# Rescheduled tail of the cross-attention and routed-FFN kernel: last-batch values bank, engine split and closing order on every compute engine

A Trainium2 kernel in raw Bass, reviewed for correctness before it was run.

## The reference

~~~python
import numpy as np
import jax
import jax.numpy as jnp
def _softmax(x, axis=-1):
    return jax.nn.softmax(x, axis=axis)
def _gelu(x):
    return jax.nn.gelu(x, approximate=True)
def _silu(x):
    return jax.nn.silu(x)
def _sigmoid(x):
    return jax.nn.sigmoid(x)
def _layernorm(x, axis=-1, eps=1e-05):
    m = jnp.mean(x, axis=axis, keepdims=True)
    v = jnp.var(x, axis=axis, keepdims=True)
    return (x - m) / jnp.sqrt(v + eps)
def _scatter_add(tgt, idx, src, axis=0):
    return tgt.at[idx].add(src)
def _segment_sum(src, seg, n):
    return jax.ops.segment_sum(src, seg, n)
kernel_name = 'mk_xattn_ffn_d1_seqx_r4_ac5f2b'
def setup_inputs(seed: int=0):
    np.random.seed(seed)
    _w = jnp.asarray
    def _rec_inputs():
        import jax
        import jax.numpy as jnp
        _rk = jax.random.key(seed)
        x = -0.0002928 + 1 * jax.random.normal(jax.random.fold_in(_rk, 1), (128, 128, 256), jnp.float32)
        _lenS = 128 - jax.random.randint(jax.random.fold_in(_rk, 7), (128,), 0, max(1, 128 // 4) + 1, jnp.int32)
        _lenS2 = 128 - jax.random.randint(jax.random.fold_in(_rk, 8), (128,), 0, max(1, 128 // 4) + 1, jnp.int32)
        _ctx_1024P = jax.random.normal(jax.random.fold_in(_rk, 11), (128, 16, 256), jnp.float32)
        _ctx_1024c = jax.random.dirichlet(jax.random.fold_in(_rk, 511), 0.3 * jnp.ones((16,), jnp.float32), (128, 128))
        _ctx_1024t = jnp.einsum('bsk,bkd->bsd', _ctx_1024c, _ctx_1024P)
        _ctx_1024t = _ctx_1024t * jax.lax.rsqrt(jnp.mean(jnp.square(_ctx_1024t)) + 1e-12) * 0.953939
        ctx_1024 = -1.39393e-06 + 0.999914 * (_ctx_1024t + 0.3 * jax.random.normal(jax.random.fold_in(_rk, 611), (128, 128, 256), jnp.float32))
        return (x, ctx_1024)
    x, ctx_1024 = _rec_inputs()
    def _L0_xattn_setup():
        import jax, jax.numpy as jnp
        import numpy as np
        import math
        B, T, E, H = (2, 512, 256, 16)
        D = E // H
        key = jax.random.key(seed)
        ks = jax.random.split(key, 8)
        s = 1.0 / math.sqrt(E)
        return {'input': jax.random.normal(ks[0], (B, T, E), jnp.float32), 'encoded_features': jax.random.normal(ks[1], (B, T, E), jnp.float32), 'Wq': jax.random.normal(ks[2], (E, E), jnp.float32) * s, 'bq': jnp.zeros((E,), jnp.float32), 'Wkv': jax.random.normal(ks[3], (E, 2 * E), jnp.float32) * s, 'bkv': jnp.zeros((2 * E,), jnp.float32), 'Wo': jax.random.normal(ks[4], (E, E), jnp.float32) * s, 'bo': jnp.zeros((E,), jnp.float32)}
    _L0_xattn_all = _L0_xattn_setup()
    _L0_xattn_in = {k: v for k, v in _L0_xattn_all.items() if k in ('Wq', 'bq', 'Wkv', 'bkv', 'Wo', 'bo')}
    del _L0_xattn_all
    def _L0_ffn_setup():
        import jax, jax.numpy as jnp
        import numpy as np
        CAPACITY_RATIO = 0.75
        key = jax.random.key(seed)
        k1, k2, k3 = jax.random.split(key, 3)
        B, L, D = (4, 2048, 256)
        x = jax.random.normal(k1, (B, L, D), dtype=jnp.float32)
        w_router = jax.random.normal(k2, (D,), dtype=jnp.float32) * 0.02
        w_block = jax.random.normal(k3, (D, D), dtype=jnp.float32) * 0.02
        return {'x': x, 'w_router': w_router, 'w_block': w_block}
    _L0_ffn_all = _L0_ffn_setup()
    _L0_ffn_in = {k: v for k, v in _L0_ffn_all.items() if k in ('w_router', 'w_block')}
    del _L0_ffn_all
    return {'x': x, 'ctx_1024': ctx_1024, 'L0_xattn_Wq': _L0_xattn_in['Wq'], 'L0_xattn_bq': _L0_xattn_in['bq'], 'L0_xattn_Wkv': _L0_xattn_in['Wkv'], 'L0_xattn_bkv': _L0_xattn_in['bkv'], 'L0_xattn_Wo': _L0_xattn_in['Wo'], 'L0_xattn_bo': _L0_xattn_in['bo'], 'L0_ffn_w_router': _L0_ffn_in['w_router'], 'L0_ffn_w_block': _L0_ffn_in['w_block']}
def reference(x, ctx_1024, L0_xattn_Wq, L0_xattn_bq, L0_xattn_Wkv, L0_xattn_bkv, L0_xattn_Wo, L0_xattn_bo, L0_ffn_w_router, L0_ffn_w_block):
    import jax
    import jax.numpy as jnp
    def _L0_xattn_ref(input, encoded_features, Wq, bq, Wkv, bkv, Wo, bo):
        import jax, jax.numpy as jnp
        import numpy as np
        import math
        B, T, E, H = (2, 512, 256, 16)
        D = E // H
        b, tq, _ = input.shape
        tk = encoded_features.shape[1]
        q = (input @ Wq + bq).reshape(b, tq, H, D).transpose(0, 2, 1, 3)
        kv = (encoded_features @ Wkv + bkv).reshape(b, tk, 2, H, D).transpose(2, 0, 3, 1, 4)
        k, v = (kv[0], kv[1])
        scores = jnp.einsum('bhqd,bhkd->bhqk', q, k) / math.sqrt(D)
        attn = jax.nn.softmax(scores, axis=2)
        out = jnp.einsum('bhqk,bhkd->bhqd', attn, v)
        out = out.transpose(0, 2, 1, 3).reshape(b, tq, H * D)
        return out @ Wo + bo
    def _L0_ffn_ref(x, w_router, w_block):
        import jax, jax.numpy as jnp
        import numpy as np
        CAPACITY_RATIO = 0.75
        B, L, D = x.shape
        k = max(1, int(L * CAPACITY_RATIO))
        scores = jnp.einsum('bld,d->bl', x, w_router)
        _, top_idx = jax.lax.top_k(scores, k)
        selected = jnp.take_along_axis(x, top_idx[:, :, None], axis=1)
        processed = jax.nn.gelu(jnp.einsum('bkd,de->bke', selected, w_block))
        batch_idx = jnp.arange(B)[:, None]
        out = x.at[batch_idx, top_idx].set(processed)
        return out
    x = x + _L0_xattn_ref(_layernorm(x, axis=-1), ctx_1024, L0_xattn_Wq, L0_xattn_bq, L0_xattn_Wkv, L0_xattn_bkv, L0_xattn_Wo, L0_xattn_bo)
    x = x + _L0_ffn_ref(_layernorm(x, axis=-1), L0_ffn_w_router, L0_ffn_w_block)
    return x
_drawn_inputs = setup_inputs
def setup_inputs(seed=0):
    import zlib
    import numpy as np
    out = dict(_drawn_inputs(seed))
    spreads = {'L0_xattn_bq': (0.0, 0.1), 'L0_xattn_bkv': (0.0, 0.1), 'L0_xattn_bo': (0.0, 0.1)}
    factors = {}
    for name, (base, spread) in spreads.items():
        noise = np.random.default_rng([zlib.crc32(name.encode()), seed]).standard_normal(out[name].shape)
        drawn = base * np.exp(spread * noise) if base else spread * noise
        out[name] = jnp.asarray(drawn.astype(out[name].dtype))
    for name, factor in factors.items():
        out[name] = (out[name] * factor).astype(out[name].dtype)
    return out
~~~

## The kernel before

This version passed the check below.

Parts that the change does not touch are left out, as marked.

~~~python
import math
from contextlib import ExitStack
import concourse.bass as bass
from concourse import mybir
def cross_attention_routed_ffn(
    nc: bass.Bass,
    x: bass.AP,
    ctx_in: bass.AP,
    w_q: bass.AP,
    b_q: bass.AP,
    w_kv: bass.AP,
    b_kv: bass.AP,
    w_o: bass.AP,
    b_o: bass.AP,
    w_router: bass.AP,
    w_block: bass.AP,
    out: bass.AP,
):
    f32 = mybir.dt.float32
    f32r = mybir.dt.float32r
    ALU = mybir.AluOpType
    ACT = mybir.ActivationFunctionType
    AX = mybir.AxisListType
    B, T, E = x.shape
    H = 16
    D = E // H
    P = 128
    C = E // P
    J = 4
    KEEP = int(T * 0.75)
    DROP = T - KEEP
    EPS = 1e-5
    LOWEST = -3.4028234663852886e38
    SCALE = 1.0 / D ** 0.5
    assert T == P and E == C * P and B % 16 == 0 and DROP % 8 == 0
    GROUP = 8
    R = 16
    CUBIC = 0.044715
    SLOPE = (2.0 / math.pi) ** 0.5
    ZW = E + 2
    ctx = ExitStack()
    with ctx:
        def sb(name, shape, dt=f32):
            return ctx.enter_context(nc.sbuf_tensor(name, shape, dt))
        def sem(name):
            return ctx.enter_context(nc.semaphore(name))
# ... lines 47 to 98 left out
        ps_s = ctx.enter_context(nc.psum_tensor("ps_s", [P, J + 1, C, 2, T], f32))
        ps_t = ctx.enter_context(nc.psum_tensor("ps_t", [P, 512], f32))
        ps_a = ctx.enter_context(nc.psum_tensor("ps_a", [P, 512], f32))
        ps_q = ctx.enter_context(nc.psum_tensor("ps_q", [P, 512], f32))
        ps_attn, ps_v, ps_proj = ps_a[:, 0:E], ps_a[:, E:2 * E], ps_a[:, E:2 * E]
        ps_xt = ps_q[:, 0:E]
        ps_z = ps_t[:, 0:ZW]
        ps_fifth = ps_s[:, J, :, :, :].rearrange("p c q t -> p (c q t)")
        ps_cand, ps_keep, ps_mean = ps_fifth[0:GROUP, 0:T], ps_fifth[:, T:T + GROUP], ps_a[:, 0:ZW]
        def bank(b, j):
            return J if j == 0 and b % 2 == 1 else j
        def inputs_bank(b):
            return ps_a if b == 1 else ps_t
        def has(b):
            return 0 <= b < B
        def upto(b):
            return min(b + 1, B)
        def pair(b):
            return b % R // 2
        def landed(b):
            return b // R * 16 + 16
        x_in = [sem(f"x_in{i}") for i in range(8)]
        c_in = [sem(f"c_in{i}") for i in range(8)]
        stored = [sem(f"stored{i}") for i in range(8)]
        w_in = {n: sem(f"w_{n}_in") for n in "qkvoz"}
        qk_bias_in, vo_bias_in = sem("qk_bias_in"), sem("vo_bias_in")
# ... lines 125 to 164 left out
        score_mm = sem("score_mm")
        cand_ready = sem("cand_ready")
        top_found = sem("top_found")
        top_dropped = sem("top_dropped")
        keep_row_ready = sem("keep_row_ready")
        keep_mm = sem("keep_mm")
        keep_col_ready = sem("keep_col_ready")
        beta_ready = sem("beta_ready")
        u_ready, u_act_ready = sem("u_ready"), sem("u_act_ready")
        square_act_ready, gelu_dve_ready = sem("square_act_ready"), sem("gelu_dve_ready")
        final_ready = sem("final_ready")
        block = ctx.enter_context(nc.Block())
        U_ON_ACT = tuple(range(B - 13, B - 8)) + tuple(range(B - 5, B))
        SQUARE_ON_ACT, GELU_ON_DVE = B - 5, B - 7
        def u_on_act(b):
            return sum(1 for n in U_ON_ACT if n <= b)
        @block.sync
        def _(sp):
            def load_x(b):
                if b % 2 == 0 and has(b):
                    if has(b - R):
                        sp.wait_ge(x1_ready, upto(b + 1 - R))
                    sp.dma_start(x_sb[:, b % R:b % R + 2, :],
                                 x[b:b + 2, :, :].rearrange("b t e -> t b e")).then_inc(x_in[pair(b)], 16)
            def load_c(b):
# ... lines 190 to 225 left out
            with nc.allow_non_contiguous_dma(reason="a vector of 256 elements, once"):
                sp.dma_start(w_z_sb[:, :, E:E + 1], w_router.rearrange("(c p a) -> p c a", p=P, a=1)).then_inc(w_in["z"], 16)
            sp.dma_start(bv_sb[:, :], b_kv[E:2 * E].rearrange("(a e) -> a e", a=1).to_broadcast([P, E])).then_inc(vo_bias_in, 16)
            sp.dma_start(bo_sb[:, :], b_o.rearrange("(a e) -> a e", a=1).to_broadcast([P, E])).then_inc(vo_bias_in, 16)
            queries_even_odd(0)
# ... lines 231 to 244 left out
        def _(pe):
# ... lines 246 to 273 left out
            def scores(b):
# ... lines 275 to 279 left out
                if has(b - 1):
                    pe.wait_ge(exp_ready[1], upto(b - 1))
                for c in range(C):
                    for j in range(J):
# ... lines 284 to 288 left out
            def router_bank_free(b):
                if b % GROUP == 5 and has(b - 13):
                    pe.wait_ge(cand_ready, upto(b - 13 + 7))
                if b % GROUP == 1 and has(b - 17):
                    pe.wait_ge(keep_col_ready, upto(b - 17 + 7))
            def transpose_inputs(b, settled=False):
                if not has(b):
# ... lines 296 to 311 left out
            def transpose_x1(b, settled=False):
                if not has(b):
                    return
                if not settled:
                    pe.wait_ge(x1_ready, upto(b))
                if b % 2 == 1:
                    pe.wait_ge(k_ready, upto(b + 5))
                else:
                    pe.wait_ge(q_raw_ready, upto(b + 6))
                if not has(b + 6):
                    pe.wait_ge(xt_ready, upto(b - 1))
                for c in range(C):
                    mm = nc.tensor.transpose(ps_xt[:, c * T:(c + 1) * T], x1_sb[:, b % R, c * P:(c + 1) * P], ident[:, :])
                mm.then_inc(xt_mm, 1)
            def scaled_values_ready(b):
                pe.wait_ge(v_pad_ready, upto(b))
            def attention(b, settled=False):
                if not has(b):
                    return
                if not settled:
                    scaled_values_ready(b)
                if b == B - 2:
                    pe.wait_ge(v_ready, upto(b + 1))
                elif has(b - 1):
                    pe.wait_ge(x1_ready, upto(b - 1))
                for c in range(C):
                    for par in range(2):
                        for j in range(J):
                            mm = nc.tensor.matmul(ps_attn[32 * j:32 * j + 32, c * T:(c + 1) * T],
                                                  v_pad[:, b % 2, c * J + j, par:par + 2, :].rearrange("p a d -> p (a d)"),
                                                  e_sb[:, b % 4, j, c, par, :],
                                                  start=(par == 0), stop=(par == 1))
                mm.then_inc(a_mm, 1)
            def values(b):
                if not has(b):
                    return
                if b == 0:
                    pe.wait_ge(w_lo_ready["v"], 1)
                    pe.wait_ge(w_z_ready, 1)
                if b == B - 1:
                    pe.wait_ge(x1_ready, upto(b - 2))
                elif has(b - 1):
                    pe.wait_ge(o_ready, upto(b - 1))
                n, h = (b // 2) % 4, b % 2
                three_terms(ps_v,
                            lambda a, c: (t_hi, t_lo)[a][:, n, 1, c, h * T:(h + 1) * T],
                            lambda a, c: (w_hi, w_lo)[a]["v"][:, c, :]).then_inc(v_mm, 1)
            def block_product(b, settled=False):
                if not has(b):
                    return
                if not settled:
                    pe.wait_ge(xt_ready, upto(b))
                pe.wait_ge(t_lo_ready, upto(b + 9))
                if has(b - 1) and not has(b + 9):
                    pe.wait_ge(z_ready, upto(b - 1))
                full_terms(ps_z,
                           lambda c: xt_sb[:, b % 2, c * T:(c + 1) * T],
                           lambda c: w_z_sb[:, c, :]).then_inc(z_mm, 1)
            def queries_or_keys(b, kind, settled=False):
# ... lines 371 to 391 left out
                mm.then_inc((q_mm, k_mm)[kind], 2)
            def projection(b, settled=False):
                if not has(b):
                    return
                if not settled:
                    pe.wait_ge(o_ready, upto(b))
                pe.wait_ge(v_ready, upto(b + 1))
                if b == 0:
                    pe.wait_ge(w_in["o"], 16)
# ... lines 401 to 403 left out
            def candidates(b):
                if b % GROUP == 0 and has(b):
                    pe.wait_ge(z_ready, upto(b + 7))
                    pe.wait_ge(exp_ready[0], upto(b + 11))
                    r = b % R
                    nc.tensor.transpose(ps_cand, z_sb[:, r:r + GROUP, E], ident[:, :]).then_inc(score_mm, 8)
            def keep_columns(b):
                if b % GROUP == 0 and has(b):
                    pe.wait_ge(keep_row_ready, upto(b + 7))
                    pe.wait_ge(exp_ready[0], upto(b + 15))
                    nc.tensor.transpose(ps_keep, keep_row[:, :], ident[0:GROUP, 0:GROUP]).then_inc(keep_mm, 8)
            transpose_inputs(0)
            transpose_inputs(1)
# ... lines 417 to 441 left out
                projection(s - 2, sure)
                pair_ready(s + 1, sure)
                inputs_ready(s + 6)
                block_product(s - 4, sure)
                if sure:
                    scaled_values_ready(s - 1)
                transpose_x1(s - 3, sure)
                router_bank_free(s + 1)
                attention(s - 1, sure)
            scores(B - 1)
            values(B - 2)
            projection(B - 3)
            block_product(B - 5)
            transpose_x1(B - 4)
            values(B - 1)
            attention(B - 2)
            keep_columns(B - 16)
            transpose_x1(B - 3)
            block_product(B - 4)
            projection(B - 2)
            attention(B - 1)
            transpose_x1(B - 2)
            projection(B - 1)
            block_product(B - 3)
            transpose_x1(B - 1)
            block_product(B - 2)
            block_product(B - 1)
            candidates(B - 8)
            keep_columns(B - 8)
        @block.scalar
        def _(act):
            def weights_high(n):
                act.wait_ge(w_in[n], 16)
                nc.scalar.activation(w_hi[n][:, :, :], raw_w[n], ACT.Copy,
                                     scale=SCALE if n == "q" else 1.0).then_inc(w_hi_ready[n], 1)
            def exps(b, j, settled=False):
                if not has(b):
                    return
                act.wait_ge(max_ready[j], upto(b))
                if j == 3 and has(b - 4) and not settled:
                    act.wait_ge(a_mm, upto(b - 4))
                for c in range(C):
                    for par in range(2):
                        h = c * 2 * J + 2 * j + par
                        last = nc.scalar.activation(e_sb[:, b % 4, j, c, par, :], ps_s[:, bank(b, j), c, par, :], ACT.Exp,
                                                    bias=neg_max[:, b % 4, h:h + 1],
                                                    accum_out=sums[:, b % 4, h:h + 1])
                last.then_inc(exp_ready[j], 1)
            def inputs_high(b, settled=False):
                if has(b):
# ... lines 492 to 495 left out
                    nc.scalar.copy(t_hi[:, n, :, :, h * T:(h + 1) * T].rearrange("p k c t -> p (k c) t"),
                                   inputs_bank(b)[:, :].rearrange("p (n t) -> p n t", t=T)).then_inc(t_hi_ready, 1)
            def attention_copy(b, settled=False):
                if has(b):
                    act.wait_ge(a_mm, upto(b))
                    if has(b - 2) and not settled:
                        act.wait_ge(o_mm, upto(b - 2))
                    nc.scalar.copy(o_sb[:, b % 2, :], ps_attn).then_inc(o_ready, 1)
            def gelu_square(b):
                act.wait_ge(z_ready, upto(b))
                if b - 4 < GELU_ON_DVE:
# ... lines 507 to 509 left out
                nc.scalar.activation(g_sb[:, b % 4, :], z_sb[:, b % R, 0:E], ACT.Square).then_inc(square_act_ready, 1)
            def unprocessed(b):
                g, k, r = (b // GROUP) % 2, b % GROUP, b % R
                act.wait_ge(beta_ready, upto(b))
                act.wait_ge(xt_mm, upto(b))
                nc.scalar.activation(x1_sb[:, r, :], x1_sb[:, r, :], ACT.Identity, bias=beta[:, g, k:k + 1],
                                     scale=alpha[:, g, k:k + 1]).then_inc(u_act_ready, 1)
            def gelu_tanh(b):
                if has(b):
                    act.wait_ge(cubic_ready, upto(b))
# ... lines 520 to 535 left out
            exps(1, 2)
            exps(1, 1)
            exps(1, 0)
            for s in range(2, B):
                sure = 20 <= s < B - 1
                attention_copy(s - 2, sure)
                gelu_tanh(s - 7)
                inputs_high(s + 5, sure)
                exps(s, 3, sure)
                exps(s, 2)
                exps(s, 1)
                exps(s, 0)
            attention_copy(B - 2)
            gelu_square(B - 5)
            gelu_tanh(B - 7)
            gelu_square(B - 4)
            attention_copy(B - 1)
            gelu_tanh(B - 6)
            for b in range(B - 13, B - 8):
                unprocessed(b)
            gelu_tanh(B - 5)
            gelu_square(B - 3)
            gelu_tanh(B - 4)
            gelu_square(B - 2)
            gelu_tanh(B - 3)
            gelu_square(B - 1)
            gelu_tanh(B - 2)
            gelu_tanh(B - 1)
            for b in range(B - 5, B):
                unprocessed(b)
        @block.vector
        def _(dve):
            nc.vector.memset(v_pad[:, :, :, :, :], 0.0).then_inc(v_pad_zero, 1)
            def weights_low(n):
                dve.wait_ge(w_hi_ready[n], 1)
                nc.vector.scalar_tensor_tensor(w_lo[n][:, :, :], raw_w[n], SCALE if n == "q" else 1.0,
                                               w_hi[n][:, :, :].bitcast(f32), ALU.mult,
                                               ALU.subtract).then_inc(w_lo_ready[n], 1)
            def centre_block_weights():
                dve.wait_ge(w_mean_mm, 1)
                for c in range(C):
                    last = nc.vector.tensor_tensor(w_z_sb[:, c, :], w_z_sb[:, c, :], ps_mean, ALU.add)
                last.then_inc(w_z_ready, 1)
            def maxima(b, j):
                if not has(b):
                    return
                dve.wait_ge(s_mm[j], upto(b))
                nc.vector.tensor_reduce(neg_max[:, b % 4, :].rearrange("p (c j q) -> p j c q", c=C, j=J)[:, j, :, :],
                                        ps_s[:, bank(b, j), :, :, :], AX.X, ALU.max, negate=True).then_inc(max_ready[j], 1)
            def x1_transposed(b, settled=False):
                if has(b):
                    dve.wait_ge(xt_mm, upto(b))
                    if has(b - 2) and not settled:
                        dve.wait_ge(z_mm, upto(b - 2))
                    nc.vector.tensor_copy(xt_sb[:, b % 2, :], ps_xt).then_inc(xt_ready, 1)
            def residual(b, settled=False):
                if has(b):
                    dve.wait_ge(o_mm, upto(b))
                    if not settled:
                        dve.wait_ge(xb_ready, upto(b))
                    nc.vector.tensor_tensor(x1_sb[:, b % R, :], ps_proj, x_sb[:, b % R, :],
                                            ALU.add).then_inc(x1_ready, 1)
            def stats2(b):
                if has(b):
                    dve.wait_ge(x1_ready, upto(b))
                    nc.vector.bn_stats(st2[:, b % 4, :], x1_sb[:, b % R, :]).then_inc(st2_ready, 1)
            def aggregate2(b):
                if has(b):
                    dve.wait_ge(st2_ready, upto(b))
                    nc.vector.bn_aggr(mv2[:, b % R, :], st2[:, b % 4, :]).then_inc(mv2_ready, 1)
            def stats1(b):
                if has(b):
                    if b % 2 == 0:
                        dve.wait_ge(x_in[pair(b)], landed(b))
                    nc.vector.bn_stats(st1[:, b % 4, :], x_sb[:, b % R, :]).then_inc(st1_ready, 1)
            def aggregate1(b):
                if has(b):
                    dve.wait_ge(st1_ready, upto(b))
                    nc.vector.bn_aggr(mv1[:, b % R, :], st1[:, b % 4, :]).then_inc(mv1_ready, 1)
            def inverse_sums(b):
                if has(b):
                    dve.wait_ge(exp_ready[0], upto(b))
                    nc.vector.reciprocal(recip[:, b % 4, :], sums[:, b % 4, :]).then_inc(recip_ready, 1)
            def inputs_low(b):
                if has(b):
# ... lines 621 to 627 left out
            def queries(b, settled=False):
                if b % 2 == 0 and has(b):
# ... lines 630 to 632 left out
                    if b == 0:
                        dve.wait_ge(qk_bias_in, 32)
                        nc.vector.tensor_scalar(bq_sb[:, :], bq_sb[:, :], SCALE, None, ALU.mult).then_inc(bq_scaled, 1)
                        dve.wait_ge(bq_scaled, 1)
                    nc.vector.tensor_tensor(q_raw[:, (b // 2) % 2, :, :, :].rearrange("p c b t -> p c (b t)"),
                                            ps_q[:, :].rearrange("p (c t) -> p c t", c=C),
                                            bq_sb[:, :].rearrange("p (c a) -> p c a", a=1).to_broadcast([P, C, 2 * T]),
                                            ALU.add).then_inc(q_raw_ready, 2)
            def keys(b, settled=False):
                if b % 2 == 0 and has(b):
# ... lines 643 to 646 left out
                        dve.wait_ge(qk_bias_in, 32)
                    nc.vector.tensor_tensor(k_sb[:, (b // 2) % 2, :, :],
                                            ps_q[:, :].rearrange("p (c t) -> p c t", c=C),
                                            bk_sb[:, :].rearrange("p (c a) -> p c a", a=1).to_broadcast([P, C, 2 * T]),
                                            ALU.add).then_inc(k_ready, 2)
            def values_and_bias(b, settled=False):
                if has(b):
                    dve.wait_ge(v_mm, upto(b))
                    if b == 0:
                        dve.wait_ge(vo_bias_in, 32)
                    if has(b - 2) and not settled:
                        dve.wait_ge(v_pad_ready, upto(b - 2))
                    nc.vector.tensor_tensor(v_sb[:, b % 2, :], ps_v, bv_sb[:, :], ALU.add).then_inc(v_ready, 1)
            def product_scaled(b, settled=False):
                if has(b):
                    dve.wait_ge(z_mm, upto(b))
                    if not settled:
                        dve.wait_ge(rstd2_ready, upto(b))
                    if b % 2 == 0 and has(b - R):
                        dve.wait_ge(stored[pair(b)], landed(b - R))
                    if b == 0:
                        dve.wait_ge(w_lo_ready["v"], 1)
                    nc.vector.tensor_scalar(z_sb[:, b % R, :], ps_z, rstd2[:, b % R:b % R + 1], None,
                                            ALU.mult).then_inc(z_ready, 1)
            def gelu_product(b):
                dve.wait_ge(tanh_ready, upto(b))
                nc.vector.scalar_tensor_tensor(z_sb[:, b % R, 0:E], g_sb[:, b % 4, :], 1.0, z_sb[:, b % R, 0:E],
                                               ALU.add, ALU.mult).then_inc(gelu_dve_ready, 1)
            def router(b, step):
                if b % GROUP or not has(b):
                    return
                if step == 0:
                    dve.wait_ge(score_mm, upto(b + 7))
                    nc.vector.tensor_scalar(cand[:, :], ps_cand[:, ::-1], -1.0, None, ALU.mult).then_inc(cand_ready, 8)
                elif step <= 8:
                    rnd, replace = divmod(step - 1, 2)
                    if replace:
                        dve.wait_ge(top_found, b + 2 * rnd + 2)
                        nc.vector.match_replace(cand[:, :], top8[:, :], cand[:, :], LOWEST).then_inc(top_dropped, 2)
                    else:
                        if rnd == 0:
                            dve.wait_ge(cand_ready, b + 8)
                        else:
                            dve.wait_ge(top_dropped, b + 2 * rnd)
                        nc.vector.max(top8[:, :], cand[:, :]).then_inc(top_found, 2)
                elif step == 9:
                    dve.wait_ge(top_dropped, b + 8)
                    if has(b - 1):
                        dve.wait_ge(keep_mm, b)
                    nc.vector.tensor_scalar(keep_row[:, ::-1], cand[:, :], LOWEST, None, ALU.is_gt).then_inc(keep_row_ready, 8)
                elif step == 10:
                    dve.wait_ge(keep_mm, b + 8)
                    dve.wait_ge(rstd2_ready, b + 8)
                    g, r = (b // GROUP) % 2, b % R
                    nc.vector.scalar_tensor_tensor(drop_rstd[:, g, :], ps_keep, -1.0, rstd2[:, r:r + GROUP], ALU.add, ALU.mult)
                    nc.vector.tensor_scalar(half_keep[:, g, :], ps_keep, 0.5, None, ALU.mult).then_inc(keep_col_ready, 8)
            def final(b, settled=False):
                if has(b):
                    if b in U_ON_ACT:
                        dve.wait_ge(u_act_ready, u_on_act(b))
                    else:
                        dve.wait_ge(u_ready, b + 1 - u_on_act(b))
                    if settled:
                        pass
                    elif b < GELU_ON_DVE:
                        dve.wait_ge(gelu_ready, upto(b))
                    else:
                        dve.wait_ge(gelu_dve_ready, b - GELU_ON_DVE + 1)
                    k, r = b % GROUP, b % R
                    nc.vector.scalar_tensor_tensor(z_sb[:, r, 0:E], z_sb[:, r, 0:E], half_keep[:, (b // GROUP) % 2, k:k + 1],
                                                   x1_sb[:, r, :], ALU.mult, ALU.add).then_inc(final_ready, 1)
            for b in range(2):
                stats1(b)
# ... lines 720 to 784 left out
                    values_and_bias(B - 1)
                router(s - 12, 1)
                router(s - 13, 3)
                router(s - 14, 5)
                router(s - 15, 7)
                final(s - 16, sure)
                stats2(s - 2)
                product_scaled(s - 4, sure)
                if s < 4:
                    for b in range(2 * s + 6, 2 * s + 8):
                        stats1(b)
                        aggregate1(b)
            router(B - 16, 8)
            x1_transposed(B - 4)
            aggregate2(B - 3)
            router(B - 16, 9)
            inverse_sums(B - 1)
            router(B - 16, 10)
            x1_transposed(B - 3)
            product_scaled(B - 4)
            gelu_product(B - 7)
            residual(B - 2)
            stats2(B - 2)
            aggregate2(B - 2)
            final(B - 16)
            final(B - 15)
            x1_transposed(B - 2)
            gelu_product(B - 6)
            residual(B - 1)
            stats2(B - 1)
            aggregate2(B - 1)
            product_scaled(B - 3)
            x1_transposed(B - 1)
            final(B - 14)
            gelu_product(B - 5)
            product_scaled(B - 2)
            final(B - 13)
            final(B - 12)
            gelu_product(B - 4)
            product_scaled(B - 1)
            final(B - 11)
            for step in range(9):
                router(B - 8, step)
            router(B - 8, 9)
            gelu_product(B - 3)
            router(B - 8, 10)
            gelu_product(B - 2)
            gelu_product(B - 1)
            final(B - 10)
            final(B - 9)
            for b in range(B - 8, B):
                final(b)
        @block.gpsimd
        def _(pool):
            nc.gpsimd.memset(ident[:, :], 0.0).then_inc(mask_step, 1)
            nc.gpsimd.memset(eps_sb[:, :], EPS).then_inc(mask_step, 1)
            nc.gpsimd.memset(minus_half[:, :], -0.5).then_inc(mask_step, 1)
            nc.gpsimd.memset(w_z_sb[:, :, E + 1:E + 2], 0.0).then_inc(mask_step, 1)
            nc.gpsimd.memset(minus_mean[:, :], -1.0 / E).then_inc(mask_step, 1)
            pool.wait_ge(mask_step, 5)
            nc.gpsimd.affine_select(out=ident[:, :], in_=ident[:, :], compare_op=ALU.not_equal, fill=1.0, base=0,
                                    pattern=[[-1, P]], channel_multiplier=1).then_inc(const_ready, 1)
            nc.gpsimd.memset(q_eo[:, :, :, :, :, :], 0.0).then_inc(q_eo_zero, 1)
            pool.wait_ge(v_pad_zero, 1)
            def rstd1_of_pair(b):
                if b % 2 == 0 and has(b):
                    r = slice(b % R, b % R + 2)
                    pool.wait_ge(mv1_ready, upto(b + 1))
                    nc.gpsimd.tensor_tensor(ve1[:, r], mv1[:, r, 1], eps_sb[:, :], ALU.add).then_inc(ve1_ready, 2)
                    nc.gpsimd.tensor_scalar(neg_m1[:, r], mv1[:, r, 0], -1.0, None, ALU.mult)
                    pool.wait_ge(ve1_ready, upto(b + 1))
                    nc.gpsimd.tensor_tensor(rstd1[:, r], ve1[:, r], minus_half[:, :], ALU.pow).then_inc(rstd1_ready, 2)
            def normalise(b, settled=False):
                if has(b):
# ... lines 859 to 862 left out
                    nc.gpsimd.tensor_scalar(xhat[:, b % 4, :], x_sb[:, r, :], neg_m1[:, r:r + 1], rstd1[:, r:r + 1],
                                            ALU.add, ALU.mult).then_inc(xhat_ready, 1)
            def input_and_bias(b):
                if has(b):
# ... lines 867 to 869 left out
                    nc.gpsimd.tensor_tensor(x_sb[:, b % R, :], x_sb[:, b % R, :], bo_sb[:, :],
                                            ALU.add).then_inc(xb_ready, 1)
            def values_over_sums(b, settled=False):
                if has(b):
                    pool.wait_ge(recip_ready, upto(b))
                    if not settled:
                        pool.wait_ge(v_ready, upto(b))
                    if has(b - 2) and not settled:
                        pool.wait_ge(a_mm, upto(b - 2))
                    nc.gpsimd.tensor_tensor(v_pad[:, b % 2, :, 0:3:2, :],
                                            v_sb[:, b % 2, :].rearrange("p (g q d) -> p g q d", q=2, d=D),
                                            recip[:, b % 4, :].rearrange("p (g q a) -> p g q a", q=2, a=1)
                                            .to_broadcast([P, H // 2, 2, D]),
                                            ALU.mult).then_inc(v_pad_ready, 1)
            def rstd2_of_pair(b):
                if b % 2 == 0 and has(b):
                    r = slice(b % R, b % R + 2)
                    pool.wait_ge(mv2_ready, upto(b + 1))
                    nc.gpsimd.tensor_tensor(ve2[:, r], mv2[:, r, 1], eps_sb[:, :], ALU.add).then_inc(ve2_ready, 2)
                    pool.wait_ge(ve2_ready, upto(b + 1))
                    nc.gpsimd.tensor_tensor(rstd2[:, r], ve2[:, r], minus_half[:, :], ALU.pow).then_inc(rstd2_ready, 2)
            def rstd2_of_one(b):
                pool.wait_ge(mv2_ready, upto(b))
                nc.gpsimd.tensor_tensor(ve2[:, b % R:b % R + 1], mv2[:, b % R:b % R + 1, 1], eps_sb[:, 0:1], ALU.add).then_inc(ve2_ready, 1)
                pool.wait_ge(ve2_ready, upto(b))
                nc.gpsimd.tensor_tensor(rstd2[:, b % R:b % R + 1], ve2[:, b % R:b % R + 1], minus_half[:, 0:1],
                                        ALU.pow).then_inc(rstd2_ready, 1)
            def gelu_square(b, settled=False):
                if has(b):
                    pool.wait_ge(z_ready, upto(b))
                    if has(b - 4) and not settled:
                        pool.wait_ge(gelu_ready, upto(b - 4))
                    nc.gpsimd.tensor_tensor(g_sb[:, b % 4, :], z_sb[:, b % R, 0:E], z_sb[:, b % R, 0:E],
                                            ALU.mult).then_inc(square_ready, 1)
            def gelu_factor(b):
                if has(b):
# ... lines 906 to 909 left out
                    nc.gpsimd.tensor_scalar(g_sb[:, b % 4, :], g_sb[:, b % 4, :], CUBIC, 1.0,
                                            ALU.mult, ALU.add).then_inc(factor_ready, 1)
            def gelu_cubic(b):
                if has(b):
                    pool.wait_ge(factor_ready, upto(b))
                    nc.gpsimd.tensor_tensor(g_sb[:, b % 4, :], g_sb[:, b % 4, :], z_sb[:, b % R, 0:E],
                                            ALU.mult).then_inc(cubic_ready, 1)
            def gelu_sum(b):
                if has(b):
                    pool.wait_ge(tanh_ready, upto(b))
                    nc.gpsimd.tensor_scalar(g_sb[:, b % 4, :], g_sb[:, b % 4, :], 1.0, 1.0,
                                            ALU.add, ALU.mult).then_inc(gelu_sum_ready, 1)
            def gelu_product(b):
                if has(b):
                    pool.wait_ge(gelu_sum_ready, upto(b))
                    nc.gpsimd.tensor_tensor(z_sb[:, b % R, 0:E], g_sb[:, b % 4, :], z_sb[:, b % R, 0:E],
                                            ALU.mult).then_inc(gelu_ready, 1)
            def scale_and_shift(b):
                if b % GROUP == 0 and has(b):
                    g, r = (b // GROUP) % 2, b % R
                    pool.wait_ge(keep_col_ready, upto(b + 7))
                    nc.gpsimd.tensor_tensor(beta[:, g, :], drop_rstd[:, g, :], mv2[:, r:r + GROUP, 0], ALU.mult)
                    nc.gpsimd.tensor_scalar(alpha[:, g, :], drop_rstd[:, g, :], -1.0, 1.0, ALU.mult, ALU.add).then_inc(beta_ready, 8)
            def unprocessed(b, settled=False):
                if has(b):
                    g, k, r = (b // GROUP) % 2, b % GROUP, b % R
                    pool.wait_ge(beta_ready, upto(b))
                    if not settled:
                        pool.wait_ge(xt_mm, upto(b))
                    nc.gpsimd.tensor_scalar(x1_sb[:, r, :], x1_sb[:, r, :], alpha[:, g, k:k + 1], beta[:, g, k:k + 1],
                                            ALU.mult, ALU.add).then_inc(u_ready, 1)
            rstd1_of_pair(0)
            normalise(0)
# ... lines 943 to 968 left out
                rstd1_of_pair(s + 9)
                rstd2_of_pair(s - 4)
                gelu_square(s - 5, sure)
                values_over_sums(s - 1, sure)
                scale_and_shift(s - 16)
                unprocessed(s - 16, sure)
                gelu_factor(s - 5)
                gelu_sum(s - 7)
                input_and_bias(s + 4)
                gelu_cubic(s - 5)
                gelu_product(s - 7)
            rstd2_of_pair(B - 4)
            gelu_factor(B - 5)
            scale_and_shift(B - 16)
            values_over_sums(B - 1)
            gelu_cubic(B - 5)
            unprocessed(B - 16)
            unprocessed(B - 15)
            rstd2_of_one(B - 2)
            gelu_factor(B - 4)
            gelu_cubic(B - 4)
            unprocessed(B - 14)
            rstd2_of_one(B - 1)
            gelu_factor(B - 3)
            gelu_cubic(B - 3)
            gelu_factor(B - 2)
            gelu_cubic(B - 2)
            gelu_factor(B - 1)
            gelu_cubic(B - 1)
            scale_and_shift(B - 8)
            for b in range(B - 8, B - 5):
                unprocessed(b)
_INS = ["x", "ctx_1024", "L0_xattn_Wq", "L0_xattn_bq", "L0_xattn_Wkv", "L0_xattn_bkv", "L0_xattn_Wo", "L0_xattn_bo",
        "L0_ffn_w_router", "L0_ffn_w_block"]
def kernel(**inputs):
    import numpy as _np
    import concourse.bacc as _bacc
    from concourse import mybir as _mybir
    from concourse.bass_utils import run_bass_kernel_spmd as _run
    nc = _bacc.Bacc("TRN2", target_bir_lowering=False, num_devices=1)
    arrays, args = {}, []
    for name in _INS:
        a = _np.ascontiguousarray(inputs[name])
        arrays[f"in_{name}"] = a
        args.append(nc.dram_tensor(f"in_{name}", a.shape, _mybir.dt.from_np(a.dtype), kind="ExternalInput").ap())
    shape = inputs["x"].shape
    args.append(nc.dram_tensor("out", shape, _mybir.dt.float32, kind="ExternalOutput").ap())
# ... lines 1016 to 1019 left out
~~~

## The change

The change shortens the drain after the main loop, when the last batches leave the pipeline. The values product of the last batch goes to a score bank that is already free, so attention for batch B-2 need not wait for it. One attention copy and the last scale-and-shift move to the vector engine, and the pass-through rows are split anew between the scalar engine and GpSimd. The closing sequences of all compute engines are interleaved again to match.

~~~diff
--- before.py
+++ after.py
@@ -108,8 +108,10 @@
         def bank(b, j):
             return J if j == 0 and b % 2 == 1 else j
         def inputs_bank(b):
             return ps_a if b == 1 else ps_t
+        def values_bank(b):
+            return ps_s[:, 0, :, :, :].rearrange("p c q t -> p (c q t)")[:, 0:E] if b == B - 1 else ps_v
         def has(b):
             return 0 <= b < B
         def upto(b):
             return min(b + 1, B)
@@ -173,9 +175,9 @@
         u_ready, u_act_ready = sem("u_ready"), sem("u_act_ready")
         square_act_ready, gelu_dve_ready = sem("square_act_ready"), sem("gelu_dve_ready")
         final_ready = sem("final_ready")
         block = ctx.enter_context(nc.Block())
-        U_ON_ACT = tuple(range(B - 13, B - 8)) + tuple(range(B - 5, B))
+        U_ON_ACT = (B - 16, B - 14, B - 12, B - 10, B - 9, B - 8, B - 7, B - 5, B - 4, B - 2, B - 1)
         SQUARE_ON_ACT, GELU_ON_DVE = B - 5, B - 7
         def u_on_act(b):
             return sum(1 for n in U_ON_ACT if n <= b)
         @block.sync
@@ -329,11 +331,9 @@
                 if not has(b):
                     return
                 if not settled:
                     scaled_values_ready(b)
-                if b == B - 2:
-                    pe.wait_ge(v_ready, upto(b + 1))
-                elif has(b - 1):
+                if has(b - 1):
                     pe.wait_ge(x1_ready, upto(b - 1))
                 for c in range(C):
                     for par in range(2):
                         for j in range(J):
@@ -348,13 +348,13 @@
                 if b == 0:
                     pe.wait_ge(w_lo_ready["v"], 1)
                     pe.wait_ge(w_z_ready, 1)
                 if b == B - 1:
-                    pe.wait_ge(x1_ready, upto(b - 2))
+                    pe.wait_ge(exp_ready[0], upto(b - 1))
                 elif has(b - 1):
                     pe.wait_ge(o_ready, upto(b - 1))
                 n, h = (b // 2) % 4, b % 2
-                three_terms(ps_v,
+                three_terms(values_bank(b),
                             lambda a, c: (t_hi, t_lo)[a][:, n, 1, c, h * T:(h + 1) * T],
                             lambda a, c: (w_hi, w_lo)[a]["v"][:, c, :]).then_inc(v_mm, 1)
             def block_product(b, settled=False):
                 if not has(b):
@@ -450,22 +450,22 @@
                 attention(s - 1, sure)
             scores(B - 1)
             values(B - 2)
             projection(B - 3)
+            values(B - 1)
             block_product(B - 5)
             transpose_x1(B - 4)
-            values(B - 1)
             attention(B - 2)
+            block_product(B - 4)
+            transpose_x1(B - 3)
+            projection(B - 2)
             keep_columns(B - 16)
-            transpose_x1(B - 3)
-            block_product(B - 4)
-            projection(B - 2)
+            block_product(B - 3)
             attention(B - 1)
             transpose_x1(B - 2)
             projection(B - 1)
-            block_product(B - 3)
+            block_product(B - 2)
             transpose_x1(B - 1)
-            block_product(B - 2)
             block_product(B - 1)
             candidates(B - 8)
             keep_columns(B - 8)
         @block.scalar
@@ -544,26 +544,33 @@
                 exps(s, 3, sure)
                 exps(s, 2)
                 exps(s, 1)
                 exps(s, 0)
-            attention_copy(B - 2)
+            gelu_tanh(B - 8)
             gelu_square(B - 5)
             gelu_tanh(B - 7)
             gelu_square(B - 4)
             attention_copy(B - 1)
             gelu_tanh(B - 6)
-            for b in range(B - 13, B - 8):
-                unprocessed(b)
+            unprocessed(B - 16)
+            gelu_square(B - 3)
+            unprocessed(B - 14)
             gelu_tanh(B - 5)
-            gelu_square(B - 3)
+            unprocessed(B - 12)
+            gelu_square(B - 2)
             gelu_tanh(B - 4)
-            gelu_square(B - 2)
+            unprocessed(B - 10)
             gelu_tanh(B - 3)
             gelu_square(B - 1)
+            unprocessed(B - 9)
             gelu_tanh(B - 2)
             gelu_tanh(B - 1)
-            for b in range(B - 5, B):
-                unprocessed(b)
+            unprocessed(B - 8)
+            unprocessed(B - 7)
+            unprocessed(B - 5)
+            unprocessed(B - 4)
+            unprocessed(B - 2)
+            unprocessed(B - 1)
         @block.vector
         def _(dve):
             nc.vector.memset(v_pad[:, :, :, :, :], 0.0).then_inc(v_pad_zero, 1)
             def weights_low(n):
@@ -587,8 +594,11 @@
                     dve.wait_ge(xt_mm, upto(b))
                     if has(b - 2) and not settled:
                         dve.wait_ge(z_mm, upto(b - 2))
                     nc.vector.tensor_copy(xt_sb[:, b % 2, :], ps_xt).then_inc(xt_ready, 1)
+            def attention_copy(b):
+                dve.wait_ge(a_mm, upto(b))
+                nc.vector.tensor_copy(o_sb[:, b % 2, :], ps_attn).then_inc(o_ready, 1)
             def residual(b, settled=False):
                 if has(b):
                     dve.wait_ge(o_mm, upto(b))
                     if not settled:
@@ -655,9 +665,9 @@
                     if b == 0:
                         dve.wait_ge(vo_bias_in, 32)
                     if has(b - 2) and not settled:
                         dve.wait_ge(v_pad_ready, upto(b - 2))
-                    nc.vector.tensor_tensor(v_sb[:, b % 2, :], ps_v, bv_sb[:, :], ALU.add).then_inc(v_ready, 1)
+                    nc.vector.tensor_tensor(v_sb[:, b % 2, :], values_bank(b), bv_sb[:, :], ALU.add).then_inc(v_ready, 1)
             def product_scaled(b, settled=False):
                 if has(b):
                     dve.wait_ge(z_mm, upto(b))
                     if not settled:
@@ -699,8 +709,13 @@
                     dve.wait_ge(rstd2_ready, b + 8)
                     g, r = (b // GROUP) % 2, b % R
                     nc.vector.scalar_tensor_tensor(drop_rstd[:, g, :], ps_keep, -1.0, rstd2[:, r:r + GROUP], ALU.add, ALU.mult)
                     nc.vector.tensor_scalar(half_keep[:, g, :], ps_keep, 0.5, None, ALU.mult).then_inc(keep_col_ready, 8)
+            def scale_and_shift(b):
+                g, r = (b // GROUP) % 2, b % R
+                dve.wait_ge(keep_col_ready, upto(b + 7))
+                nc.vector.tensor_scalar(alpha[:, g, :], drop_rstd[:, g, :], -1.0, 1.0, ALU.mult, ALU.add)
+                nc.vector.tensor_tensor(beta[:, g, :], drop_rstd[:, g, :], mv2[:, r:r + GROUP, 0], ALU.mult).then_inc(beta_ready, 8)
             def final(b, settled=False):
                 if has(b):
                     if b in U_ON_ACT:
                         dve.wait_ge(u_act_ready, u_on_act(b))
@@ -793,48 +808,61 @@
                 if s < 4:
                     for b in range(2 * s + 6, 2 * s + 8):
                         stats1(b)
                         aggregate1(b)
+            x1_transposed(B - 4)
             router(B - 16, 8)
-            x1_transposed(B - 4)
             aggregate2(B - 3)
+            attention_copy(B - 2)
             router(B - 16, 9)
+            product_scaled(B - 4)
+            x1_transposed(B - 3)
             inverse_sums(B - 1)
-            router(B - 16, 10)
-            x1_transposed(B - 3)
-            product_scaled(B - 4)
-            gelu_product(B - 7)
             residual(B - 2)
             stats2(B - 2)
             aggregate2(B - 2)
+            router(B - 16, 10)
+            gelu_product(B - 7)
+            product_scaled(B - 3)
+            x1_transposed(B - 2)
             final(B - 16)
-            final(B - 15)
-            x1_transposed(B - 2)
             gelu_product(B - 6)
             residual(B - 1)
             stats2(B - 1)
             aggregate2(B - 1)
-            product_scaled(B - 3)
+            product_scaled(B - 2)
             x1_transposed(B - 1)
+            final(B - 15)
+            gelu_product(B - 5)
             final(B - 14)
-            gelu_product(B - 5)
-            product_scaled(B - 2)
+            product_scaled(B - 1)
             final(B - 13)
+            for step in range(4):
+                router(B - 8, step)
+            gelu_product(B - 4)
+            router(B - 8, 4)
+            router(B - 8, 5)
             final(B - 12)
-            gelu_product(B - 4)
-            product_scaled(B - 1)
+            router(B - 8, 6)
+            router(B - 8, 7)
             final(B - 11)
-            for step in range(9):
-                router(B - 8, step)
+            router(B - 8, 8)
             router(B - 8, 9)
+            final(B - 10)
+            router(B - 8, 10)
+            scale_and_shift(B - 8)
             gelu_product(B - 3)
-            router(B - 8, 10)
+            final(B - 9)
+            final(B - 8)
+            final(B - 7)
+            final(B - 6)
+            final(B - 5)
+            final(B - 4)
             gelu_product(B - 2)
             gelu_product(B - 1)
-            final(B - 10)
-            final(B - 9)
-            for b in range(B - 8, B):
-                final(b)
+            final(B - 3)
+            final(B - 2)
+            final(B - 1)
         @block.gpsimd
         def _(pool):
             nc.gpsimd.memset(ident[:, :], 0.0).then_inc(mask_step, 1)
             nc.gpsimd.memset(eps_sb[:, :], EPS).then_inc(mask_step, 1)
@@ -977,28 +1005,27 @@
                 input_and_bias(s + 4)
                 gelu_cubic(s - 5)
                 gelu_product(s - 7)
             rstd2_of_pair(B - 4)
+            values_over_sums(B - 1)
             gelu_factor(B - 5)
+            rstd2_of_one(B - 2)
             scale_and_shift(B - 16)
-            values_over_sums(B - 1)
             gelu_cubic(B - 5)
-            unprocessed(B - 16)
-            unprocessed(B - 15)
-            rstd2_of_one(B - 2)
             gelu_factor(B - 4)
             gelu_cubic(B - 4)
-            unprocessed(B - 14)
-            rstd2_of_one(B - 1)
+            unprocessed(B - 15)
             gelu_factor(B - 3)
             gelu_cubic(B - 3)
+            rstd2_of_one(B - 1)
+            unprocessed(B - 13)
             gelu_factor(B - 2)
             gelu_cubic(B - 2)
+            unprocessed(B - 11)
             gelu_factor(B - 1)
             gelu_cubic(B - 1)
-            scale_and_shift(B - 8)
-            for b in range(B - 8, B - 5):
-                unprocessed(b)
+            unprocessed(B - 6)
+            unprocessed(B - 3)
 _INS = ["x", "ctx_1024", "L0_xattn_Wq", "L0_xattn_bq", "L0_xattn_Wkv", "L0_xattn_bkv", "L0_xattn_Wo", "L0_xattn_bo",
         "L0_ffn_w_router", "L0_ffn_w_block"]
 def kernel(**inputs):
     import numpy as _np
~~~

## The check

The check is the build for the chip, then a run in the instruction-level simulator with its race detector on. The run must end, and the outputs must be finite and agree with the reference within bounds. The ways it can end:

A. it passes
B. a data race: two accesses to the same memory (SBUF, PSUM or DRAM) that nothing orders, a PSUM bank conflict among them
C. a semaphore race: a wait that different increments can meet, or an increment or clear that is not ordered with a wait and can change what the wait sees
D. deadlock or hang: instructions wait on each other for ever, whether the build finds the cycle, the simulator stops, or the run times out
E. NaN or inf turns up in an output or on the way
F. wrong values: finite, but they differ from the reference by more than the check allows
G. a read of memory that was never written or still holds another tile's data, or an access out of bounds
H. the build refuses the kernel: no space, an operand or instruction that the hardware rules do not allow, or a check of the builder such as low-precision accumulation
I. the chip stops the program with an error

## The review, before the run

B = 128 throughout. The engines share only explicit semaphores, so each moved call needs its increments and waits recounted.

**Values bank.** `values_bank(B - 1)` is bank 0 of `ps_s`.
- Batch 126 is even, so its j = 0 scores use bank 0; batch 127 is odd and uses bank 4. The last reader of bank 0 is therefore `exps(B - 2, 0)`.
- `pe.wait_ge(exp_ready[0], upto(b - 1))` covers that read, and the maxima precede the exps.
- The slice is 256 fp32 inside one 2 KiB bank.
- Attention for B-2 no longer shares a bank with this product, so dropping its `v_ready` wait is sound. `x1_ready` still covers the residual's read of `ps_a`.

**Attention copy on the vector engine.**
- It omits the `o_mm` wait, but DVE has already waited for `o_mm` in `residual(B - 3)`, so slot `b % 2` of `o_sb` is free.
- `o_ready` gets B increments: ACT for 0..B-3 and B-1, DVE for B-2. The last one needs `a_mm` = B, which PE issues after `projection(B - 2)` has waited for B-1. The increments are ordered.

**Scale and shift on DVE.** `rstd2_ready` in router step 10 covers `mv2`. The GpSimd increment to 120 precedes the DVE increment to 128 through ACT's `unprocessed(B - 16)` and `final(B - 16)`.

**Pass-through split.** `U_ON_ACT` has 11 entries in ascending order, matching ACT's calls. GpSimd does B-15, B-13, B-11, B-6 and B-3. The `u_ready` and `u_act_ready` thresholds agree.

**Deadlock.** The new PE order was followed against DVE, ACT and GpSimd, including `block_product(B - 3)`, `attention(B - 1)`, `final(B - 16)` and `rstd2_of_one(B - 1)`. Each visible wait has a producer that can proceed.

**Tanh stage, the least trustworthy place.** ACT's loop is `for s in range(2, B)` with `gelu_tanh(s - 7)`. Its last trip, s = 127, already runs batch 120 = B-8. The old tail therefore began at B-7. The new tail begins with `gelu_tanh(B - 8)`, and the loop is unchanged, so batch 120 runs twice. The second call's only visible wait, `cubic_ready` for B-8, is already met.

The body's last lines are not shown. The consumers and the existing tail imply that it rewrites `g_sb[:, b % 4, :]` and adds one to `tanh_ready`. Two conflicts follow.

1. Slot 120 % 4 = 0.
   - GpSimd's `gelu_sum(B - 8)` waits for `tanh_ready` >= 121, which the first call meets. It then rewrites slot 0, and `gelu_product(B - 8)` reads it.
   - ACT's second call touches slot 0 with nothing ordering it against these. Between the two calls ACT waits on `max_ready` and `a_mm`. No GpSimd signal issued after `gelu_sum(B - 8)` feeds either.
   - On ACT, `gelu_ready` for B-8 guards only the later reuse of slot 0 by `gelu_square(B - 4)`.

2. `tanh_ready` is one ahead from here on.
   - The second call lifts it to 122. DVE's `gelu_product(B - 7)` waits for `upto(B - 7)` = 122, so it is released before `gelu_tanh(B - 7)` has run on slot 1.
   - The same slip holds through `gelu_product(B - 1)`, which is released by tanh of B-2.

In simulated time the values may survive. GpSimd probably finishes batch 120 during the last exps, and DVE reaches its products late. A happens-before detector reports the missing order anyway. All `tanh_ready` increments come from ACT in order, so this is a data race on `g_sb` rather than a semaphore race. The extra increment cannot block anything, because all waits are `wait_ge`.

**Build, numerics and uninitialised reads.** The new DVE copy and the operands in the moved calls have legal shapes and engines. No new buffer is read before it is written.

Chances: A 4%, B 87%, C 3%, D 1%, E 0.5%, F 3%, G 0.5%, H 0.5%, I 0.5%.

Forecast: B

## The result

The version failed with a data race.

~~~text
RaceCondition: Single-core race (core 0)
READ(g_sb) without proper synchronization with prior op WRITE(g_sb) which is Pool instruction #1460, but this READ is only synchronized with Pool instructions through #1451.
Prior Instruction I-20426 :  PL TensorScalarPtr wait:S[tanh_ready]>=121 out=[dt.float32@g_sb_set:[[1024, 128], [1, 256]]] in=[dt.float32@g_sb_set:[[1024, 128], [1, 256]], 1, 1] op0=AluOpType.add reverse0=False op1=AluOpType.mult reverse1=False apply_transpose=False is_tensor_scalar_addr=False is_scalar_tensor_tensor=False is_tensor_tensor_scan=False negate_second_output=False  update:S[gelu_sum_ready]++1
Current Instruction I-12807 : ACT Activation wait:S[cubic_ready]>=121 out=[dt.float32@g_sb_set:[[1024, 128], [1, 256]]] in=[dt.float32@g_sb_set:[[1024, 128], [1, 256]], 0, 0.7978845608028654, 0] func=ActivationFunctionType.Tanh  update:S[tanh_ready]++1
~~~

## The repair

A later version passed the same check. Against the failing version:

~~~diff
--- before.py
+++ after.py
@@ -539,19 +539,18 @@
             for s in range(2, B):
                 sure = 20 <= s < B - 1
                 attention_copy(s - 2, sure)
                 gelu_tanh(s - 7)
                 inputs_high(s + 5, sure)
                 exps(s, 3, sure)
                 exps(s, 2)
                 exps(s, 1)
                 exps(s, 0)
-            gelu_tanh(B - 8)
             gelu_square(B - 5)
             gelu_tanh(B - 7)
             gelu_square(B - 4)
             attention_copy(B - 1)
             gelu_tanh(B - 6)
             unprocessed(B - 16)
             gelu_square(B - 3)
             unprocessed(B - 14)
             gelu_tanh(B - 5)
~~~

## Why

**The fault.** The new scalar-engine tail opens with `gelu_tanh(B - 8)`, but the unchanged loop above it already runs that batch. The loop is `for s in range(2, B)` with `gelu_tanh(s - 7)`. With B = 128 its last trip is s = 127, which is batch 120 = B - 8. Together with the tail's B-7 to B-1, the earlier kernel ran each of the 128 batches once. The failing version issues 129 tanh activations, with batch 120 twice.

**The two instructions in the message.**
- The prior write waits for `tanh_ready` >= 121, adds 1, multiplies by 1 and updates `gelu_sum_ready`. That is `gelu_sum(b)` with `upto(b)` = 121, so b = 120.
- The current read is a Tanh on ACT waiting for `cubic_ready` >= 121, so it is `gelu_tanh(120)`. Its input and output are both `g_sb`; by `g_sb[:, b % 4, :]` that is slot 120 % 4 = 0.

**Why nothing orders them.** The first call raises `tanh_ready` to 121 and releases `gelu_sum(120)` on GpSimd, which rewrites slot 0. ACT then goes through the exps of batch 127 and reaches the second call. That call's wait, `cubic_ready` >= 121, was met before the first call and says nothing about `gelu_sum(120)`. Since the prior write is itself released by the first call's increment, the unordered read is the second call's.

The instruction numbers agree, provided the hidden start of GpSimd's loop body emits nothing in the last two trips and waits are not numbered as instructions.
- Trip s = 126, in order: two instructions of `rstd2_of_pair(122)`, then `gelu_square(121)`, `values_over_sums(125)`, `unprocessed(110)`, `gelu_factor(121)`, `gelu_sum(119)`, `gelu_cubic(121)`, `gelu_product(119)`.
- Trip s = 127, up to the write: `gelu_square(122)`, `values_over_sums(126)`, `unprocessed(111)`, `gelu_factor(122)`, `gelu_sum(120)`.
- Counting back nine from #1460 gives `unprocessed(110)` as #1451. ACT can learn of it through `u_ready`, DVE's `final(110)` and a later `max_ready`.

**A second effect of the same line.** The extra increment puts `tanh_ready` one ahead for the rest of the tail. DVE's `gelu_product(B - 7)` waits for 122, which the duplicate supplies before `gelu_tanh(B - 7)` has run. The run stopped at the first report, so this is shown by arithmetic only.

**The repair.** It deletes one line, `gelu_tanh(B - 8)`, and the later version passes the same check. This cures the fault rather than silencing the detector: the unordered access no longer exists, and `tanh_ready` once more reaches exactly one count per batch. A wait added before the second call could have ordered it, but the call would still apply tanh to a finished result and still leave the semaphore one ahead (not run).

The repair leaves the rest of the change as it was: the values bank in `ps_s`, the attention copy and scale-and-shift on DVE, the new `U_ON_ACT`, and the reordered tails. Since that version passed, none of these was at fault for this check.

**What stays open.** The message lists the write of `gelu_sum(120)` as the prior access. The evidence does not show when the second call ran relative to `gelu_product(120)`, nor whether any output value was changed. A second tanh before `gelu_product(120)` would corrupt batch 120. One after `gelu_product(120)` would leave that batch's result alone.

## On a chip

Possibly: the Trainium skill's page "Trainium Architecture — The Big Picture" says the engines run in parallel, are ordered only by semaphores, and that unsynchronised access to the same memory is a real hazard. By the code, a second tanh landing before GpSimd's product would spoil batch 120, and the extra count lets DVE's later GELU products start one tanh too early. Whether the timing on a chip would bring either about was not run.

## The review in hindsight

The review named the cause, the slot and the failure class. The deciding step was to compute the last trip of an unchanged loop against the first line of the new tail: "Its last trip, s = 127, already runs batch 120 = B-8." It then asked what the second call waits for, and found `cubic_ready` already met and no GpSimd signal after `gelu_sum(B - 8)` reaching ACT. The message shows exactly that pair.

The body's last lines were hidden, and the review inferred from the consumers that the call rewrites `g_sb` and adds one to `tanh_ready`. The message's operands confirm both. Its second conflict, the early release of DVE's products, was not reached by the run and rests on the count alone. Choosing a data race over a semaphore race was also right, because every `tanh_ready` increment comes from ACT in order.

## What to carry to other kernels

When a software-pipelined loop's tail is rewritten, work out the last index each stage reaches inside the loop and check that the tail starts at the next one and that each batch is issued exactly once over the loop and the tails. A duplicated stage that updates a buffer in place need not block, because its `wait_ge` may already be met; it can then run beside the consumers that its first issue released. It also puts its completion semaphore one ahead, so every later wait on that semaphore should be recounted.
